# A change to a kernel

A Trainium2 kernel in Tile for eight cores. Each change is traced through the code before it is run; then its result is given, and at the end why.

## The inputs

From the reference program:

~~~python
kernel_name = 'mk_conv_preact_d2_conv_nhwc96_b5f0bb'
~~~

The reference program's inputs, by name, type and shape, before any split over the cores:

~~~text
x: bfloat16 [64, 56, 56, 96]
L0_conv_w_qkv: bfloat16 [96, 288]
L0_conv_b_qkv: bfloat16 [288]
L0_conv_rel_pos: bfloat16 [3, 169]
L0_conv_w_out: bfloat16 [96, 96]
L0_conv_b_out: bfloat16 [96]
L1_conv_in_proj_w: bfloat16 [384, 96]
L1_conv_conv_w: bfloat16 [192, 1, 3, 3]
L1_conv_conv_b: bfloat16 [192]
L1_conv_x_proj_weight: bfloat16 [4, 38, 192]
L1_conv_dt_projs_weight: bfloat16 [4, 192, 6]
L1_conv_dt_projs_bias: bfloat16 [4, 192]
L1_conv_A_logs: bfloat16 [768, 16]
L1_conv_Ds: bfloat16 [768]
L1_conv_ln_gamma: bfloat16 [192]
L1_conv_ln_beta: bfloat16 [192]
L1_conv_out_proj_w: bfloat16 [96, 192]
~~~

## The kernel

This version passes the check below. Parts that the changes do not touch are left out, as marked.

~~~python
import numpy as np
import concourse.bass as bass
import concourse.tile as tile
from concourse import mybir
F16, F32, BF = mybir.dt.float16, mybir.dt.float32, mybir.dt.bfloat16
AL = mybir.AluOpType
AF = mybir.ActivationFunctionType
AX = mybir.AxisListType
PSUM = bass.MemoryType.PSUM
NB = 8
HW = 3136
# ... lines 12 to 30 stand in the diff
            if i // 3 == j // 3:
                grp[i, j] = 1.0 / 3.0
# ... lines 33 to 49 stand in the diff
    nc.sync.dma_start(out=g.id16[:], in_=t_id[:, :])
    idf = wp.tile([128, 128], F32, name="idf")
# ... lines 52 to 59 stand in the diff
    nc.sync.dma_start(out=g.cen[:].rearrange("p a b -> p (a b)"), in_=t_cen[:, :])
    g.onesb = wp.tile([96, 96], BF, name="onesb")
    nc.vector.memset(g.onesb[:], 1.0)
    g.zero = wp.tile([128, 1], F32, name="zero")
    nc.vector.memset(g.zero[:], 0.0)
    g.eps5 = wp.tile([128, 1], F32, name="eps5")
    nc.vector.memset(g.eps5[:], 1e-5)
    with tc.tile_pool(name="setup", bufs=1) as sp, tc.tile_pool(name="setup_ps", bufs=2, space=PSUM) as pp:
        def load(name, shape, src, dtype=None):
            b = sp.tile(shape, BF, name=name + "_b")
            nc.sync.dma_start(out=b[:], in_=src)
            if dtype is None:
                return b
            return b
        with nc.allow_non_contiguous_dma(reason="small weights"):
            wq = load("wqkv", [96, 288], ins["L0_conv_w_qkv"][:, :])
            g.wqkv = wp.tile([96, 288], F16, name="wqkv")
            nc.vector.tensor_copy(g.wqkv[:], wq[:])
            wo = load("wout", [96, 96], ins["L0_conv_w_out"][:, :])
            g.wout = wp.tile([96, 96], F16, name="wout")
            nc.vector.tensor_copy(g.wout[:], wo[:])
            bq = load("bqkv", [96, 3], ins["L0_conv_b_qkv"][:].rearrange("(s c) -> c s", s=3))
            g.bqkv = wp.tile([96, 3], F32, name="bqkv")
            nc.vector.tensor_copy(g.bqkv[:], bq[:])
            g.bqs = wp.tile([96, 1], F32, name="bqs")
            nc.vector.tensor_scalar_mul(g.bqs[:], g.bqkv[:, 0:1], float(32 ** -0.5))
            bv16 = sp.tile([96, 1], F16, name="bv16")
            nc.vector.tensor_copy(bv16[:], g.bqkv[:, 2:3])
            bo = load("bout", [96, 1], ins["L0_conv_b_out"][:].rearrange("(c o) -> c o", o=1))
            pb = pp.tile([96, 1], F32, name="pb", tag="pp")
            nc.tensor.matmul(pb[:], g.wout[:], bv16[:], start=True, stop=True)
            g.bout = wp.tile([96, 1], F32, name="bout")
            nc.vector.tensor_tensor(g.bout[:], pb[:], bo[:], AL.add)
            rb = sp.tile([128, 3, 49], BF, name="rb")
            nc.vector.memset(rb[:], 0.0)
            rp = ins["L0_conv_rel_pos"][:, :]
            for half in range(2):
                for i in range(7):
                    for gg in range(3):
                        src = _ap(rp, 13 * i + 169 * gg, [[1, 7], [13, 7], [1, 7]])
                        p0 = half * 64 + i * 7
                        nc.scalar.dma_start(out=rb[p0:p0 + 7, gg, :].rearrange("p (a b) -> p a b", a=7), in_=src)
            g.relb = wp.tile([128, 3, 8, 49], BF, name="relb")
            for w in range(8):
                nc.vector.tensor_copy(g.relb[:, :, w, :], rb[:, :, ::-1])
            inw = load("inw", [96, 4, 96], ins["L1_conv_in_proj_w"][:, :].rearrange("(q p) c -> p q c", p=96))
            inw16 = sp.tile([96, 4, 96], F16, name="inw16")
            nc.vector.tensor_copy(inw16[:], inw[:])
            cw = load("cw", [96, 2, 9], ins["L1_conv_conv_w"][:, :, :, :].rearrange("(h p) o a b -> p h (o a b)", h=2))
            cwf = sp.tile([96, 2, 9], F32, name="cwf")
            nc.vector.tensor_copy(cwf[:], cw[:])
            g.wtap = wp.tile([96, 2, 9, 96], F16, name="wtap")
            g.wz = wp.tile([96, 2, 96], F16, name="wz")
            for hf in range(2):
                for tap in range(9):
                    sc = sp.tile([96, 96], F16, name="sc", bufs=2)
                    nc.vector.tensor_scalar_mul(sc[:], inw16[:, hf, :], cwf[:, hf, tap:tap + 1])
                    pt = pp.tile([96, 96], F16, name="pt", tag="pp")
                    nc.tensor.transpose(pt[:], sc[:], g.id16[0:96, 0:96])
                    nc.vector.tensor_copy(g.wtap[:, hf, tap, :], pt[:])
                pt = pp.tile([96, 96], F16, name="pt", tag="pp")
                nc.tensor.transpose(pt[:], inw16[:, 2 + hf, :], g.id16[0:96, 0:96])
                nc.vector.tensor_copy(g.wz[:, hf, :], pt[:])
            cb = load("cb", [96, 2], ins["L1_conv_conv_b"][:].rearrange("(h p) -> p h", h=2))
            g.convb = wp.tile([96, 2], F32, name="convb")
            nc.vector.tensor_copy(g.convb[:], cb[:])
            xp = load("xp", [38, 4, 192], ins["L1_conv_x_proj_weight"][:, :, :].rearrange("k c d -> c k d"))
            xp16 = sp.tile([38, 4, 192], F16, name="xp16")
            nc.vector.tensor_copy(xp16[:], xp[:])
            xbc = load("xbc", [32, 4, 192], ins["L1_conv_x_proj_weight"][:, 6:38, :].rearrange("k c d -> c k d"))
            xbc16 = sp.tile([32, 4, 192], F16, name="xbc16")
            nc.vector.tensor_copy(xbc16[:], xbc[:])
# ... lines 132 to 162 stand in the diff
            g.dsel = wp.tile([96, 2, 96], F16, name="dsel")
            for hf in range(2):
                nc.vector.tensor_scalar_mul(g.dsel[:, hf, :], g.id16[0:96, 0:96], dsum[:, hf:hf + 1])
            lg = load("lg", [96, 2], ins["L1_conv_ln_gamma"][:].rearrange("(h p) -> p h", h=2))
            lb = load("lb", [96, 2], ins["L1_conv_ln_beta"][:].rearrange("(h p) -> p h", h=2))
            g.lng = wp.tile([96, 2], F32, name="lng")
            g.lnb = wp.tile([96, 2], F32, name="lnb")
            nc.vector.tensor_copy(g.lng[:], lg[:])
            nc.vector.tensor_copy(g.lnb[:], lb[:])
            ow = load("ow", [96, 192], ins["L1_conv_out_proj_w"][:, :])
            ow16 = sp.tile([96, 192], F16, name="ow16")
            nc.vector.tensor_copy(ow16[:], ow[:])
            g.wop = wp.tile([96, 2, 96], F16, name="wop")
            for hf in range(2):
                pt = pp.tile([96, 96], F16, name="pt", tag="pp")
                nc.tensor.transpose(pt[:], ow16[:, hf * 96:hf * 96 + 96], g.id16[0:96, 0:96])
                nc.vector.tensor_copy(g.wop[:, hf, :], pt[:])
def _gn_coeffs(nc, g, sp, pp, mv, n):
    m2 = sp.tile([96, n, 2], F32, name="gn_m2", bufs=2)
    nc.vector.tensor_tensor(m2[:, :, 1], mv[:, :, 0], mv[:, :, 0], AL.mult)
    nc.vector.tensor_tensor(m2[:, :, 1], m2[:, :, 1], mv[:, :, 1], AL.add)
    nc.vector.tensor_copy(m2[:, :, 0], mv[:, :, 0])
    ps = pp
    nc.tensor.matmul(ps[:, 0:2 * n], g.grp[:], m2[:].rearrange("p n t -> p (n t)"), start=True, stop=True)
    gm = sp.tile([96, n, 2], F32, name="gn_gm", bufs=2)
    nc.vector.tensor_copy(gm[:].rearrange("p n t -> p (n t)"), ps[:, 0:2 * n])
    var = sp.tile([96, n], F32, name="gn_var", bufs=2)
    nc.vector.tensor_tensor(var[:], gm[:, :, 0], gm[:, :, 0], AL.mult)
    nc.vector.tensor_tensor(var[:], gm[:, :, 1], var[:], AL.subtract)
    nc.vector.tensor_scalar_max(var[:], var[:], 0.0)
    nc.scalar.activation(var[:], var[:], AF.Ln, bias=g.eps5[0:96, :])
    scl = sp.tile([96, n], F32, name="gn_scl", bufs=2)
    nc.scalar.activation(scl[:], var[:], AF.Exp, scale=-0.5)
    sh = sp.tile([96, n], F32, name="gn_sh", bufs=2)
    nc.vector.tensor_tensor(sh[:], gm[:, :, 0], scl[:], AL.mult)
    nc.vector.tensor_scalar_mul(sh[:], sh[:], -1.0)
    return scl, sh
def _attention(tc, x, g):
    nc = tc.nc
    with (
        tc.tile_pool(name="at1", bufs=1) as p1,
        tc.tile_pool(name="at2", bufs=2) as p2,
        tc.tile_pool(name="at_ps", bufs=2, space=PSUM) as psA,
        tc.tile_pool(name="at_psS", bufs=1, space=PSUM) as psS,
        tc.tile_pool(name="at_psT", bufs=1, space=PSUM) as psT,
    ):
# ... lines 209 to 215 left out
        for pr in range(4):
            xt = xts[0]
            for im in range(2):
                b = pr * 2 + im
                for i in range(7):
                    src = x[b, i * 8:(i + 1) * 8, :, :].rearrange("h (j w) c -> j h (w c)", w=8)
                    p0 = im * 64 + i * 7
                    nc.sync.dma_start(out=xt[p0:p0 + 7, :, :, :].rearrange("p h w c -> p h (w c)"), in_=src)
            xT = p2.tile([96, 2, 8, 8, 49], BF, name="xT")
            for hh in range(8):
                pt = psA.tile([96, 8, 128], BF, name="pt", tag="A")
# ... lines 227 to 233 left out
            mv = p2.tile([96, 2, 2], F32, name="mv")
            for im in range(2):
                st = p2.tile([96, 8, 6], F32, name="st")
# ... lines 237 to 246 left out
            for hh in range(8):
# ... lines 248 to 252 left out
                nc.scalar.activation(q[:].rearrange("p i w n -> p i (w n)"), pq[:, :, 0:392], AF.Identity,
                                     bias=g.bqs[:], scale=float(32 ** -0.5))
# ... lines 255 to 258 left out
                nc.scalar.activation(k[:].rearrange("p i w n -> p i (w n)"), pk[:, :, 0:392], AF.Identity,
                                     bias=g.bqkv[:, 1:2])
                pv = psA.tile([128, 2, 512], F32, name="pv", tag="A")
# ... lines 262 to 309 left out
                for par in range(2):
                    dst = oo[:].rearrange("p i (w r) n -> p r i w n", r=2)[:, par]
# ... lines 312 to 315 left out
                po = psA.tile([96, 2, 512], F32, name="po", tag="A")
                for im in range(2):
                    nc.tensor.matmul(po[:, im, 0:392], g.wout[:], oo[:, im].rearrange("p w n -> p (w n)"), start=True, stop=True)
                for im in range(2):
                    b = pr * 2 + im
                    for i in range(7):
                        nc.vector.scalar_tensor_tensor(
                            x2v[:, i, hh, :, :, b].rearrange("p j w -> p w j"),
                            po[:, im, 0:392].rearrange("p (w i j) -> p w i j", w=8, i=7)[:, :, i, :], g.bout[:],
                            xT[:, im, hh, :, :].rearrange("p w (i j) -> p w i j", i=7)[:, :, i, :], AL.add, AL.add)
def _norm(tc, g):
    nc = tc.nc
    xp = g.xp
    with (
        tc.tile_pool(name="cv1", bufs=1) as p1,
        tc.tile_pool(name="cv2", bufs=2) as p2,
        tc.tile_pool(name="cv_pg", bufs=1, space=PSUM) as pgp,
    ):
# ... lines 334 to 336 left out
        nc.gpsimd.memset(xp[:, 1:57, 57, :], 0.0)
        mv = p1.tile([96, 8, 2], F32, name="mv2")
        for b in range(8):
            st = p2.tile([96, 7, 6], F32, name="st2")
            for j in range(7):
                nc.vector.bn_stats(st[:, j, :], g.x2[:, j * 448:(j + 1) * 448, b])
            nc.vector.bn_aggr(mv[:, b, :], st[:])
        pg = pgp.tile([96, 16], F32, name="pg2")
        scl, sh = _gn_coeffs(nc, g, p1, pg, mv, 8)
        x2r = g.x2[:].rearrange("p (y x) b -> p y x b", y=56)
        for b in range(8):
            for (lo, hi) in ((0, 28), (28, 56)):
                nc.vector.tensor_scalar(xp[:, 1 + lo:1 + hi, 1:57, b], x2r[:, lo:hi, :, b],
                                        scl[:, b:b + 1], sh[:, b:b + 1], AL.mult, AL.add)
def _conv(tc, g):
    nc = tc.nc
    xp = g.xp
    with (
        tc.tile_pool(name="cv3", bufs=2) as p2,
        tc.tile_pool(name="cv_ps", bufs=2, space=PSUM) as ps,
    ):
        for r in range(0, 56, 2):
            for hf in range(2):
                pu = ps.tile([96, 2, 512], F32, name="pu", tag="pu")
                for rr in range(2):
                    for tap in range(9):
# ... lines 363 to 579 stand in the diff
                with nc.allow_non_contiguous_dma(reason="windows"):
# ... lines 581 to 592 stand in the diff
            _post(tc, g, dst)
def kernel(tc, ins, outs):
    from concourse.kernels.custom_comms import collective
    nc = tc.nc
    out = outs[0]
    mine = nc.dram_tensor("mine", [8, 56, 56, 96], BF)
    every = nc.dram_tensor("every", [64, 56, 56, 96], BF)
    _body(tc, ins, mine)
    collective(tc, "AllGather", AL.bypass, [list(range(8))], [mine[:, :, :, :]], [every[:, :, :, :]])
    for r in range(8):
        nc.sync.dma_start(out=out[r * 8:(r + 1) * 8], in_=every[r * 8:(r + 1) * 8])
~~~

## The check

Each version is built for the chip and then run in the instruction-level simulator with its race detector on. The run must end, and the outputs must be finite and agree with the reference within bounds. A version can fail by a data race, a semaphore race, a deadlock, NaN or inf, wrong values, a read of memory that it has not written, or a refusal by the build. The simulator fills memory that was never written with NaN and refuses most reads of bytes that still belong to an earlier tile. Tile gives a tile its slot at its first write; tiles of one tag take their slots in the order in which the code first writes them, while other ready work may be reordered; a deadlock over slots is found when the kernel is built.

## Change 1, to the kernel above

~~~diff
--- before.py
+++ after.py
@@ -12,19 +12,12 @@
 C = 96
 TC = 16
 NCH = HW // TC
-TB = TC * NB
+RW = 352
 def input_shard_spec():
     return {"x": (("core_a", "core_b", "hbm"), None, None, None)}
 def _ap(t, offset, dims):
     return bass.AP(tensor=t.tensor, offset=t.offset + offset, ap=[list(d) for d in dims])
 def _consts():
-    d = np.arange(96)
-    mask = np.zeros((96, 12, 8), np.float16)
-    mask[d, d % 12, d // 12] = 1
-    ysel = np.zeros((128, 12, 96), np.float16)
-    for p in range(128):
-        for g in range(12):
-            ysel[p, g, (p % 8) * 12 + g] = 1
     grp = np.zeros((96, 96), np.float32)
     for i in range(96):
         for j in range(96):
@@ -33,17 +26,20 @@
     cen = np.zeros((96, 2, 96), np.float16)
     cen[:, 0, :] = np.eye(96) - 1.0 / 192
     cen[:, 1, :] = -1.0 / 192
-    return mask, ysel, grp, cen
+    p = np.arange(128)
+    mc = np.zeros((128, 8, 16), np.float16)
+    for i in p:
+        mc[i, i % 8] = 1
+    return mc, grp, cen
 class Ctx:
     pass
 def _setup(tc, ins, g):
     nc = tc.nc
-    mask_np, ysel_np, grp_np, cen_np = _consts()
+    mc_np, grp_np, cen_np = _consts()
     wp = g.wp
     t_id = nc.inline_tensor(np.eye(128, dtype=np.float16), name="c_id")
     t_idf = nc.inline_tensor(np.eye(128, dtype=np.float32), name="c_idf")
-    t_mask = nc.inline_tensor(mask_np.reshape(96, 96), name="c_mask")
-    t_ysel = nc.inline_tensor(ysel_np.reshape(128, 12 * 96), name="c_ysel")
+    t_mc = nc.inline_tensor(mc_np.reshape(128, 128), name="c_mc")
     t_grp = nc.inline_tensor(grp_np, name="c_grp")
     t_cen = nc.inline_tensor(cen_np.reshape(96, 192), name="c_cen")
     g.id16 = wp.tile([128, 128], F16, name="id16")
@@ -52,8 +48,12 @@
     nc.sync.dma_start(out=idf[:], in_=t_idf[:, :])
     g.idb = wp.tile([128, 128], BF, name="idb")
     nc.vector.tensor_copy(g.idb[:], idf[:])
-    g.ysel = wp.tile([128, 12, 96], F16, name="ysel")
-    nc.sync.dma_start(out=g.ysel[:].rearrange("p a b -> p (a b)"), in_=t_ysel[:, :])
+    g.mc8 = wp.tile([128, 8, 8, 16], F16, name="mc8")
+    nc.vector.memset(g.mc8[:], 0.0)
+    for b in range(8):
+        nc.vector.memset(g.mc8[:, b, b, :], 1.0)
+    g.mc = wp.tile([128, 8, 16], F16, name="mc")
+    nc.sync.dma_start(out=g.mc[:].rearrange("p a b -> p (a b)"), in_=t_mc[:, :])
     g.grp = wp.tile([96, 96], F32, name="grp")
     nc.sync.dma_start(out=g.grp[:], in_=t_grp[:, :])
     g.cen = wp.tile([96, 2, 96], F16, name="cen")
@@ -132,31 +132,34 @@
             wdt = load("wdt", [96, 4, 2, 6], ins["L1_conv_dt_projs_weight"][:, :, :].rearrange("k (h p) r -> p k h r", h=2))
             wdt16 = sp.tile([96, 4, 2, 6], F16, name="wdt16")
             nc.vector.tensor_copy(wdt16[:], wdt[:])
-            g.wbc = wp.tile([96, 2, 4, 32], F16, name="wbc")
-            g.wdl = wp.tile([96, 4, 2, 192], F16, name="wdl")
+            g.wcat = wp.tile([97, 2, 896], F16, name="wcat")
+            nc.vector.memset(g.wcat[96:97], 0.0)
             for k in range(4):
                 wdtT = sp.tile([6, 192], F16, name="wdtT", bufs=2)
                 for hf in range(2):
                     pt = pp.tile([96, 32], F16, name="pt", tag="pp")
                     nc.tensor.transpose(pt[:], xbc16[:, k, hf * 96:hf * 96 + 96], g.id16[0:32, 0:32])
-                    nc.vector.tensor_copy(g.wbc[:, hf, k, :], pt[:])
+                    nc.vector.tensor_copy(g.wcat[0:96, hf, 768 + k * 32:800 + k * 32], pt[:])
                     pt2 = pp.tile([6, 96], F16, name="pt2", tag="pp")
                     nc.tensor.transpose(pt2[:], wdt16[:, k, hf, :], g.id16[0:96, 0:96])
                     nc.vector.tensor_copy(wdtT[:, hf * 96:hf * 96 + 96], pt2[:])
                 for hf in range(2):
                     pw = pp.tile([96, 192], F32, name="pw", tag="pp")
                     nc.tensor.matmul(pw[:], xp16[0:6, k, hf * 96:hf * 96 + 96], wdtT[:], start=True, stop=True)
-                    nc.vector.tensor_copy(g.wdl[:, k, hf, :], pw[:])
-            db = load("db", [96, 4, 2], ins["L1_conv_dt_projs_bias"][:, :].rearrange("k (h p) -> p k h", h=2))
-            g.dtb = wp.tile([96, 4, 2], F32, name="dtb")
-            nc.vector.tensor_copy(g.dtb[:], db[:])
+                    nc.vector.tensor_copy(g.wcat[0:96, hf, k * 192:k * 192 + 192], pw[:])
+            db = sp.tile([97, 768], BF, name="db")
+            nc.sync.dma_start(out=db[96:97, :], in_=ins["L1_conv_dt_projs_bias"][:, :].rearrange("(o k) d -> o (k d)", o=1))
+            nc.vector.tensor_copy(g.wcat[96:97, 0, 0:768], db[96:97, :])
             al = load("al", [96, 8, 16], ins["L1_conv_A_logs"][:, :].rearrange("(q p) n -> p q n", p=96))
             ea = sp.tile([96, 8, 16], F32, name="ea")
             nc.scalar.activation(ea[:], al[:], AF.Exp)
-            g.nega = wp.tile([96, 8, 16], F16, name="nega")
-            nc.vector.tensor_scalar_mul(g.nega[:], ea[:], -1.0)
-            g.msk = wp.tile([96, 12, 8], F16, name="msk")
-            nc.sync.dma_start(out=g.msk[:].rearrange("p a b -> p (a b)"), in_=t_mask[:, :])
+            nega = sp.tile([96, 8, 8, 16], F16, name="nega")
+            nc.vector.tensor_scalar_mul(nega[:], ea[:, :, None, :].to_broadcast([96, 8, 8, 16]), -1.0)
+            g.abc = wp.tile([128, 4, 192], F16, name="abc")
+            for q in range(8):
+                pa_ = pp.tile([128, 96], F32, name="pa_", tag="pp")
+                nc.tensor.matmul(pa_[:], nega[:, q].rearrange("p b n -> p (b n)"), g.id16[0:96, 0:96], start=True, stop=True)
+                nc.vector.tensor_copy(g.abc[:, q // 2, (q % 2) * 96:(q % 2) * 96 + 96], pa_[:])
             ds = load("ds", [96, 4, 2], ins["L1_conv_Ds"][:].rearrange("(k h p) -> p k h", k=4, h=2))
             dsum = sp.tile([96, 2], F32, name="dsum")
             nc.vector.reduce_sum(dsum[:], ds[:].rearrange("p k h -> p h k"), axis=AX.X)
@@ -363,217 +366,337 @@
                         dy, dx = tap // 3, tap % 3
                         nc.tensor.matmul(pu[:, rr, 0:448], g.wtap[:, hf, tap, :], xp[:, r + rr + dy, dx:dx + 56, :],
                                          start=tap == 0, stop=tap == 8)
-                nc.scalar.activation(g.u[:, hf, r * 56:(r + 2) * 56, :].rearrange("p (a t) b -> p a (t b)", a=2),
+                nc.scalar.activation(g.u[0:96, hf, r * 56:(r + 2) * 56, :].rearrange("p (a t) b -> p a (t b)", a=2),
                                      pu[:, :, 0:448], AF.Silu, bias=g.convb[:, hf:hf + 1])
-            sz = p2.tile([96, 2, 2, 448], F16, name="sz")
+            sz = p2.tile([96, 2, 8, 2, 56], F16, name="sz")
             for hf in range(2):
                 pz = ps.tile([96, 2, 512], F32, name="pz", tag="pu")
                 for rr in range(2):
                     nc.tensor.matmul(pz[:, rr, 0:448], g.wz[:, hf, :], xp[:, 1 + r + rr, 1:57, :], start=True, stop=True)
-                nc.scalar.activation(sz[:, hf], pz[:, :, 0:448], AF.Silu)
+                for rr in range(2):
+                    nc.scalar.activation(sz[:, hf, :, rr, :], pz[:, rr, 0:448].rearrange("p (t b) -> p b t", b=8), AF.Silu)
             nc.sync.dma_start(out=g.sz_d[:, :, r * 448:(r + 2) * 448],
-                              in_=sz[:].rearrange("p h a t -> p h (a t)"))
-def _perm(u, k, t0, n):
-    if k == 0:
-        return u[:, t0:t0 + n, :]
-    if k == 2:
-        a = HW - t0 - n
-        return u[:, a:a + n, :][:, ::-1, :]
-    uv = u.rearrange("p (h w) b -> p w h b", w=56)
-    if k == 1:
-        return uv[:, t0 // 56, :, :]
-    return uv[:, 55 - t0 // 56, ::-1, :]
+                              in_=sz[:].rearrange("p h b a t -> p h (b a t)"))
 def _proj(tc, g):
     nc = tc.nc
     with (
-        tc.tile_pool(name="pj", bufs=3) as p,
-        tc.tile_pool(name="pj_ps", bufs=3, space=PSUM) as ps,
-        tc.tile_pool(name="pj_bc", bufs=1, space=PSUM) as pb,
+        tc.tile_pool(name="pj", bufs=2) as p,
+        tc.tile_pool(name="pj_ps", bufs=4, space=PSUM) as ps,
+        tc.tile_pool(name="pj_px", bufs=3, space=PSUM) as psx,
     ):
-        for G in range(28):
-            bc = pb.tile([128, 2, 512], F32, name="bc")
+        for R in range(28):
+            dl = p.tile([112, 4, 8, 192], F16, name="dl")
+            du = p.tile([112, 4, 8, RW], F16, name="du")
+            for b in range(8):
+                lh = [g.u[0:97 - hi, hi, R * 112:R * 112 + 112, b] for hi in range(2)]
+                px = psx.tile([112, 320], F32, name="px")
+                for j in range(2):
+                    pd = ps.tile([112, 384], F32, name="pd")
+                    for hi in range(2):
+                        nc.tensor.matmul(pd[:], lh[hi], g.wcat[0:97 - hi, hi, j * 384:j * 384 + 384],
+                                         start=hi == 0, stop=hi == 1)
+                    nc.scalar.activation(dl[:, 2 * j:2 * j + 2, b, :], pd[:].rearrange("p (k d) -> p k d", k=2), AF.Softplus)
+                for hi in range(2):
+                    nc.tensor.matmul(px[:, 0:128], lh[hi], g.wcat[0:97 - hi, hi, 768:896], start=hi == 0, stop=hi == 1)
+                for hi in range(2):
+                    nc.tensor.matmul(px[:, 128 + hi * 96:224 + hi * 96], lh[hi][0:96], g.id16[0:96, 0:96], start=True, stop=True)
+                ut = p.tile([112, 192], F16, name="ut", bufs=3)
+                nc.vector.tensor_copy(ut[:], px[:, 128:320])
+                nc.scalar.copy(du[:, :, b, 192:224], px[:, 0:128].rearrange("p (k n) -> p k n", k=4))
+                nc.vector.tensor_tensor(du[:, 0:3, b, 0:192], dl[:, 0:3, b], ut[:, None, :].to_broadcast([112, 3, 192]), AL.mult)
+                nc.gpsimd.tensor_tensor(du[:, 3, b, 0:192], dl[:, 3, b], ut[:], AL.mult)
+                for kk, eng in ((0, nc.vector), (2, nc.gpsimd)):
+                    eng.tensor_tensor(du[:, kk:kk + 2, b, 224:352].rearrange("p k (b n) -> p k b n", b=8),
+                                      g.mc8[0:112, b, None].to_broadcast([112, 2, 8, 16]),
+                                      du[:, kk:kk + 2, b, None, 192:208].to_broadcast([112, 2, 8, 16]), AL.mult)
             for k in range(4):
-                for s in range(2):
-                    t0 = G * 112 + s * 56
-                    for hi in range(2):
-                        nc.tensor.matmul(bc[k * 32:k * 32 + 32, s, 0:448], g.wbc[:, hi, k, :], _perm(g.u[:, hi], k, t0, 56),
-                                         start=hi == 0, stop=hi == 1, tile_position=(0, k * 32))
-            bs = p.tile([128, 896], F16, name="bs")
-            nc.vector.tensor_copy(bs[:].rearrange("p (a t) -> p a t", a=2), bc[:, :, 0:448])
-            for k in range(4):
-                nc.sync.dma_start(out=g.bc_d[G * 7:G * 7 + 7, :, k, :].rearrange("c n t -> n c t"),
-                                  in_=bs[k * 32:k * 32 + 32].rearrange("p (c t) -> p c t", c=7))
-            for k in range(4):
-                for hf in range(2):
-                    pd = ps.tile([96, 2, 512], F32, name="pd")
-                    for s in range(2):
-                        t0 = G * 112 + s * 56
-                        for hi in range(2):
-                            nc.tensor.matmul(pd[:, s, 0:448], g.wdl[:, k, hi, hf * 96:hf * 96 + 96], _perm(g.u[:, hi], k, t0, 56),
-                                             start=hi == 0, stop=hi == 1)
-                    dl = p.tile([96, 2, 448], F16, name="dl")
-                    nc.scalar.activation(dl[:], pd[:, :, 0:448], AF.Softplus, bias=g.dtb[:, k, hf:hf + 1])
-                    du = p.tile([96, 2, 448], F16, name="du")
-                    for s in range(2):
-                        t0 = G * 112 + s * 56
-                        eng = nc.vector if s == 0 else nc.gpsimd
-                        eng.tensor_tensor(du[:, s].rearrange("p (t b) -> p t b", b=8), dl[:, s].rearrange("p (t b) -> p t b", b=8),
-                                          _perm(g.u[:, hf], k, t0, 56), AL.mult)
-                    nc.sync.dma_start(out=g.dl_d[G * 7:G * 7 + 7, :, k * 2 + hf, :].rearrange("c p t -> p c t"),
-                                      in_=dl[:].rearrange("p a t -> p (a t)").rearrange("p (c t) -> p c t", c=7))
-                    nc.sync.dma_start(out=g.du_d[G * 7:G * 7 + 7, k * 2 + hf].rearrange("c p t -> p c t"),
-                                      in_=du[:].rearrange("p a t -> p (a t)").rearrange("p (c t) -> p c t", c=7))
+                if k % 2 == 0:
+                    spans = [(0, 112, R * 112, 1)]
+                else:
+                    spans = [(0, 56, 2 * R, 56), (56, 112, 2 * R + 1, 56)]
+                for lo, hi_, p0, sw in spans:
+                    nc.sync.dma_start(out=_ap(g.dl_d[:, :, :, :], k * NB * HW * 192 + p0 * 192,
+                                              [[sw * 192, hi_ - lo], [HW * 192, 8], [1, 192]]), in_=dl[lo:hi_, k])
+                    nc.sync.dma_start(out=_ap(g.du_d[:, :, :, :], (k * HW + p0) * NB * RW,
+                                              [[sw * NB * RW, hi_ - lo], [1, 8 * RW]]), in_=du[lo:hi_, k].rearrange("p b c -> p (b c)"))
 def _scan(tc, g):
     nc = tc.nc
+    NG = TC // 4
+    nch = g.nch
+    ROW = NB * RW
+    PR = (0, 8, 32, 40)
     with (
         tc.tile_pool(name="sc1", bufs=1) as p1,
         tc.tile_pool(name="sc2", bufs=2) as p2,
-        tc.tile_pool(name="sc_ps", bufs=2, space=PSUM) as ps,
-        tc.tile_pool(name="sc_py", bufs=1, space=PSUM) as psy,
+        tc.tile_pool(name="sc3", bufs=3) as p3,
+        tc.tile_pool(name="sc_h", bufs=3, space=PSUM) as psh,
+        tc.tile_pool(name="sc_y", bufs=2, space=PSUM) as psy,
     ):
-        g.asel = p1.tile([96, 8, 12, 128], F16, name="asel")
-        for q in range(8):
-            for gg in range(12):
-                nc.gpsimd.tensor_tensor(
-                    g.asel[:, q, gg, :].rearrange("p (n e) -> p n e", n=16),
-                    g.nega[:, q, :, None].to_broadcast([96, 16, 8]),
-                    g.msk[:, gg, None, :].to_broadcast([96, 16, 8]), AL.mult)
-        h = [p1.tile([128, 48, TB], F16, name=f"h{j}") for j in range(2)]
-        for j in range(2):
-            nc.vector.memset(h[j][:, :, TB - 8:TB], 0.0)
-        for c in range(NCH):
-            dl = p2.tile([96, 8, TB], F16, name="dl")
-            nc.sync.dma_start(out=dl[:], in_=g.dl_d[c])
-            bb = p2.tile([128, 4, TB], F16, name="bb")
-            cc = p2.tile([128, 4, TB], F16, name="cc")
-            src = g.bc_d[c]
-            nc.sync.dma_start(out=bb[:].rearrange("p k t -> p (k t)"), in_=_ap(src, 0, [[4 * TB, 16], [0, 8], [1, 4 * TB]]))
-            nc.sync.dma_start(out=cc[:].rearrange("p k t -> p (k t)"), in_=_ap(src, 16 * 4 * TB, [[4 * TB, 16], [0, 8], [1, 4 * TB]]))
-            a = [p2.tile([128, 48, TB], F16, name=f"a{j}") for j in range(2)]
-            b = [p2.tile([128, 48, TB], F16, name=f"b{j}") for j in range(2)]
-            for j in range(2):
-                for q in range(4):
-                    kh = j * 4 + q
-                    src = g.du_d[c, kh]
-                    nc.sync.dma_start(out=b[j][:, q * 12:q * 12 + 12, :].rearrange("p g t -> p (g t)"),
-                                      in_=_ap(src, 0, [[0, 16], [12 * TB, 8], [1, 12 * TB]]))
-            for j in range(2):
-                for q in range(4):
-                    kh = j * 4 + q
-                    pp = ps.tile([128, 3, 512], F32, name="pp")
-                    for gg in range(12):
-                        nc.tensor.matmul(pp[:, gg // 4, (gg % 4) * TB:(gg % 4 + 1) * TB], g.asel[:, kh, gg, :], dl[:, kh, :],
-                                         start=True, stop=True)
-                    nc.scalar.activation(a[j][:, q * 12:q * 12 + 12, :].rearrange("p g t -> p (g t)"),
-                                         pp[:].rearrange("p a b -> p (a b)"), AF.Exp)
-            for j in range(2):
-                for kk in range(2):
-                    k = j * 2 + kk
-                    sl = b[j][:, kk * 24:kk * 24 + 24, :]
-                    nc.gpsimd.tensor_tensor(sl, sl, bb[:, None, k, :].to_broadcast([128, 24, TB]), AL.mult)
-            for t in range(TC):
-                cur = slice(t * 8, t * 8 + 8)
-                prv = slice(TB - 8, TB) if t == 0 else slice(t * 8 - 8, t * 8)
-                for j in range(2):
-                    nc.vector.tensor_tensor(h[j][:, :, cur], a[j][:, :, cur], h[j][:, :, prv], AL.mult)
-                for j in range(2):
-                    nc.vector.tensor_tensor(h[j][:, :, cur], h[j][:, :, cur], b[j][:, :, cur], AL.add)
-            for j in range(2):
-                for kk in range(2):
-                    k = j * 2 + kk
-                    nc.vector.tensor_tensor(a[j][:, kk * 24:kk * 24 + 24, :], h[j][:, kk * 24:kk * 24 + 24, :],
-                                            cc[:, None, k, :].to_broadcast([128, 24, TB]), AL.mult)
-            for hf in range(2):
-                py = psy.tile([96, 4, TB], F32, name=f"py{hf}")
-                for j in range(2):
-                    for gg in range(12):
-                        nc.tensor.matmul(py[:, 2 * j:2 * j + 2, :], g.ysel[:, gg, :],
-                                         a[j][:].rearrange("p (k g) t -> p k g t", k=2)[:, :, hf * 12 + gg, :],
-                                         start=gg == 0, stop=gg == 11)
-                ys = p2.tile([96, 4, TB], F16, name=f"ys{hf}")
-                nc.scalar.copy(ys[:, 0:2, :], py[:, 0:2, :])
-                nc.scalar.copy(ys[:, 2:4, :].rearrange("p k (t b) -> p k t b", b=8),
-                               py[:, 2:4, :].rearrange("p k (t b) -> p k t b", b=8)[:, :, ::-1, :])
-                t0 = c * TC
-                r0 = HW - t0 - TC
-                nc.sync.dma_start(out=g.y_d[:, 0, hf, t0 * 8:(t0 + TC) * 8], in_=ys[:, 0, :])
-                nc.sync.dma_start(out=g.y_d[:, 2, hf, r0 * 8:(r0 + TC) * 8], in_=ys[:, 2, :])
-                for k, s0 in ((1, t0), (3, r0)):
-                    yv = g.y_d[:, k, hf, :].rearrange("p (h w b) -> p w h b", w=56, b=8)
-                    i = 0
-                    while i < TC:
-                        w, hh = (s0 + i) // 56, (s0 + i) % 56
-                        n = min(TC - i, 56 - hh)
-                        nc.gpsimd.dma_start(out=yv[:, w, hh:hh + n, :], in_=ys[:, k, i * 8:(i + n) * 8].rearrange("p (t b) -> p t b", b=8))
-                        i += n
+        cz = [p1.tile([128, NG, 4, 2, 2, 64], F16, name=f"cz{i}") for i in range(2)]
+        for t in cz:
+            nc.gpsimd.memset(t[:], 0.0)
+        bbs = [p1.tile([64, 8 * NG, 8, 16], F16, name=f"bb{i}") for i in range(2)]
+        drs = [p1.tile([64, 8 * NG, 2, 192], F16, name=f"dr{i}") for i in range(2)]
+        for t in bbs + drs:
+            nc.gpsimd.memset(t[:], 0.0)
+        m0 = p1.tile([128, 4, 192], F16, name="m0")
+        nc.vector.memset(m0[:], 0.0)
+        CH = {}
+        def load2(c):
+            if c % 2 or c >= nch:
+                return []
+            o = CH[c]
+            todo = []
+            n2 = min(2, nch - c) * NG
+            o.du = p2.tile([128, 2 * NG, 224], F16, name="dut")
+            o.dr = drs[(c // 2) % 2]
+            o.bb = bbs[(c // 2) % 2]
+            for k in range(4):
+                off, sg = (k * HW + c * TC) * ROW, ROW
+                if k >= 2:
+                    off, sg = (k * HW + HW - 1 - c * TC) * ROW, -ROW
+                todo.append((o.dr[PR[k]:PR[k] + 8, 0:4 * n2, k % 2, :],
+                             _ap(g.du_d[:, :, :, :], off, [[RW, 8], [sg, 4 * n2], [1, 192]])))
+                todo.append((o.bb[PR[k]:PR[k] + 8, 0:4 * n2].rearrange("p t b n -> p t (b n)"),
+                             _ap(g.du_d[:, :, :, :], off + 224, [[RW, 8], [sg, 4 * n2], [1, 128]])))
+                off4 = off if k < 2 else off - 3 * ROW
+                todo.append((o.du[k * 32:k * 32 + 32, 0:n2],
+                             _ap(g.du_d[:, :, :, :], off4, [[RW, 32], [4 * sg, n2], [1, 224]])))
+            return todo
+        def issue(todo, n):
+            for out, in_ in todo[:n]:
+                nc.sync.dma_start(out=out, in_=in_)
+            del todo[:n]
+        def load(c):
+            o = Ctx()
+            CH[c] = o
+            o.ad = p3.tile([128, 4, TC, 192], F16, name="ad")
+            o.e = CH[c - c % 2]
+            for k in range(4):
+                pos = c * TC if k < 2 else HW - TC - c * TC
+                nc.sync.dma_start(out=o.ad[:, k].rearrange("p t d -> p (t d)"),
+                                  in_=_ap(g.dl_d[:, :, :, :], k * NB * HW * 192 + pos * 192, [[HW * 192, 8], [0, 16], [1, TC * 192]]))
+        def prep_masks(c):
+            o = CH[c]
+            du = o.e.du[:, (c % 2) * NG:(c % 2) * NG + NG]
+            cbd = p2.tile([128, NG, 8, 16], F16, name="cbd")
+            nc.vector.tensor_tensor(cbd[:], g.mc[:, None].to_broadcast([128, NG, 8, 16]),
+                                    du[:, :, None, 208:224].to_broadcast([128, NG, 8, 16]), AL.mult)
+            o.cbd = cbd
+            bc = p2.tile([128, NG, 16], F16, name="bcp")
+            nc.vector.tensor_tensor(bc[:], du[:, :, 192:208], du[:, :, 208:224], AL.mult)
+            o.cb = p2.tile([128, NG], F32, name="cbs")
+            nc.vector.reduce_sum(o.cb[:], bc[:], axis=AX.X)
+            o.dcb = p2.tile([128, NG, 128], F16, name="dcb")
+            for gi in range(NG):
+                nc.scalar.activation(o.dcb[:, gi], g.id16[:], AF.Copy, scale=o.cb[:, gi:gi + 1])
+        def prep_y(c, gi):
+            o = CH[c]
+            yc = psy.tile([128, 512], F32, name="yc")
+            nc.tensor.matmul(yc[:, 256:384], o.cbd[:, gi].rearrange("p b n -> p (b n)"), g.id16[:], start=True, stop=True)
+            nc.tensor.matmul(yc[:, 0:192], o.dcb[:, gi], o.e.du[:, (c % 2) * NG + gi, 0:192], start=True, stop=False)
+            z = cz[c % 2]
+            for k1 in range(2):
+                dst = z[:, gi, 0, 0, k1, :]
+                dst = _ap(dst, 32 * k1, [list(dst.ap[0]), [128, 2], [256 + 8, 4], [1, 8]])
+                nc.scalar.copy(dst, yc[:, 256:384].rearrange("p (k l j b) -> p k l j b", k=2, l=2, j=4)[:, :, k1])
+            return yc
+        def prodA(c, i):
+            o = CH[c]
+            if i % 2 == 0:
+                sl = o.ad[:, 0:2, i:i + 2, :]
+                nc.gpsimd.tensor_tensor(sl, sl, g.abc[:, 0:2, None, :].to_broadcast([128, 2, 2, 192]), AL.mult)
+            elif i % 4 == 1:
+                lo = TC - 3 - i
+                sl = o.ad[:, 2, lo + 1:lo + 4, :]
+                nc.gpsimd.tensor_tensor(sl, sl, g.abc[:, 2, None, :].to_broadcast([128, 3, 192]), AL.mult)
+                sl = o.ad[:, 2, lo, :]
+                nc.vector.tensor_tensor(sl, sl, g.abc[:, 2, :], AL.mult)
+            else:
+                lo = TC - 1 - i
+                sl = o.ad[:, 3, lo:lo + 4, :]
+                nc.vector.tensor_tensor(sl, sl, g.abc[:, 3, None, :].to_broadcast([128, 4, 192]), AL.mult)
+        def expA(c, gi, kk):
+            o = CH[c]
+            lo = gi * 4 if kk == 0 else TC - 4 - gi * 4
+            sl = o.ad[:, kk * 2:kk * 2 + 2, lo:lo + 4, :]
+            nc.scalar.activation(sl, sl, AF.Exp)
+        nst = nch * TC
+        Y, H, M = {}, {}, {}
+        def jk(s, k):
+            return (s % 4) if k < 2 else 3 - (s % 4)
+        def outer(s):
+            if s >= nst:
+                return
+            c, gi = s // TC, (s % TC) // 4
+            o = CH[c]
+            H[s] = [psh.tile([128, 512], F32, name=f"h{i}") for i in range(2)]
+            for q in range(2):
+                r0 = q * 32
+                nc.tensor.matmul(H[s][q][:, 0:384],
+                                 o.e.bb[r0:r0 + 32, s % (2 * TC)].rearrange("p b n -> p (b n)"),
+                                 o.e.dr[r0:r0 + 32, s % (2 * TC)].rearrange("p k d -> p (k d)"), start=True, stop=False, tile_position=(r0, 0))
+        def mul(s):
+            c, i = s // TC, s % TC
+            if s == 0:
+                M[s] = m0
+                return
+            o = CH[c]
+            m = p2.tile([128, 4, 192], F16, name="m", bufs=10)
+            M[s] = m
+            h = H.pop(s - 1)
+            ir = TC - 1 - i
+            nc.vector.tensor_tensor(m[:, 0:2], o.ad[:, 0:2, i, :], h[0][:, 0:384].rearrange("p (k d) -> p k d", k=2), AL.mult)
+            nc.vector.tensor_tensor(m[:, 2:4], o.ad[:, 2:4, ir, :], h[1][:, 0:384].rearrange("p (k d) -> p k d", k=2), AL.mult)
+        def ident(s):
+            for q in range(2):
+                nc.tensor.matmul(H[s][q][:, 0:384], g.id16[:], M[s][:, 2 * q:2 * q + 2].rearrange("p k d -> p (k d)"), start=False, stop=True)
+        def ymm(s):
+            c, gi = s // TC, (s % TC) // 4
+            yc = Y[s // 4]
+            for k in (0, 2, 1, 3):
+                r0 = k // 2 * 64
+                nc.tensor.matmul(yc[r0:r0 + 64, 0:192], cz[c % 2][:, gi, jk(s, k), k // 2, k % 2, :], M[s][:, k],
+                                 start=False, stop=s % 4 == 3 and k % 2 == 1, tile_position=(0, r0))
+            del M[s]
+        load(0)
+        issue(load2(0), 99)
+        load(1)
+        todo = []
+        for i in range(TC):
+            prodA(0, i)
+        for gi in range(NG):
+            expA(0, gi, 0)
+            expA(0, gi, 1)
+        prep_masks(0)
+        outer(0)
+        YS = {}
+        ET = mybir.EngineType
+        sched = tc.manual_schedule(engines={ET.PE, ET.DVE, ET.Activation, ET.Pool, ET.SP})
+        sched.__enter__()
+        def step(s):
+            c, i = s // TC, s % TC
+            live = s < nst
+            if live and i == 0 and c + 2 < nch:
+                load(c + 2)
+                todo.extend(load2(c + 2))
+            if live:
+                mul(s)
+                if c + 1 < nch:
+                    prodA(c + 1, i)
+                    if i == 9:
+                        prep_masks(c + 1)
+                if i >= 3:
+                    issue(todo, 1)
+                ident(s)
+                if s % 2 == 0:
+                    outer(s + 1)
+                    outer(s + 2)
+            if s % 2 == 1:
+                for y in (s - 3, s - 2):
+                    if 0 <= y < nst:
+                        ymm(y)
+            n = s // 4
+            if s % 4 == 0 and s < nst:
+                Y[n] = prep_y(n // NG, n % NG)
+            if s % 2 == 1 and c + 1 < nch and live:
+                expA(c + 1, i // 4, (i % 4) // 2)
+            if s % 4 == 2 and s >= 6:
+                gy = (s - 6) // 4
+                if gy < nst // 4:
+                    cy, gi = gy // NG, gy % NG
+                    if gi == 0:
+                        YS[cy] = p2.tile([128, NG, 192], F16, name="ys")
+                    ys = YS[cy]
+                    nc.scalar.copy(ys[:, gi, :], Y.pop(gy)[:, 0:192])
+                    if gi == NG - 1:
+                        YR = NB * 192
+                        for k in range(4):
+                            off, sg = (k * HW + cy * TC) * YR, 4 * YR
+                            if k >= 2:
+                                off, sg = (k * HW + HW - 4 - cy * TC) * YR, -4 * YR
+                            nc.sync.dma_start(out=_ap(g.y_d[:, :, :, :], off, [[192, 32], [sg, NG], [1, 192]]),
+                                              in_=ys[k * 32:k * 32 + 32])
+        for s in range(nst + 8):
+            step(s)
+        sched.__exit__(None, None, None)
 def _post(tc, g, dst):
     nc = tc.nc
     with (
-        tc.tile_pool(name="po", bufs=3) as p,
-        tc.tile_pool(name="po_ps", bufs=2, space=PSUM) as ps,
-        tc.tile_pool(name="po_p1", bufs=1, space=PSUM) as ps1,
+        tc.tile_pool(name="po", bufs=2) as p,
+        tc.tile_pool(name="po_a", bufs=2, space=PSUM) as psa,
+        tc.tile_pool(name="po_t", bufs=2, space=PSUM) as pst,
+        tc.tile_pool(name="po_f", bufs=2, space=PSUM) as psf,
     ):
-        for r in range(56):
-            cols = slice(r * 448, r * 448 + 448)
-            yy = p.tile([96, 4, 2, 448], F16, name="yy")
-            nc.sync.dma_start(out=yy[:], in_=g.y_d[:, :, :, cols])
-            sz = p.tile([96, 2, 448], F16, name="szp")
-            nc.sync.dma_start(out=sz[:], in_=g.sz_d[:, :, cols])
-            uu = p.tile([96, 2, 448], F16, name="uu")
-            nc.sync.dma_start(out=uu[:], in_=g.u_d[:, :, cols])
-            xx = p.tile([96, 448], BF, name="xx")
-            nc.sync.dma_start(out=xx[:], in_=g.x2_d[:, cols])
-            ysum = p.tile([96, 2, 448], F16, name="ysum")
-            pa = ps.tile([96, 2, 512], F32, name="pa", tag="pa")
-            for hf in range(2):
-                for k in range(4):
-                    nc.tensor.matmul(pa[:, hf, 0:448], g.id16[0:96, 0:96], yy[:, k, hf, :], start=k == 0, stop=False)
-                nc.tensor.matmul(pa[:, hf, 0:448], g.dsel[:, hf, :], uu[:, hf, :],
-                                 start=False, stop=True)
-            nc.scalar.copy(ysum[:], pa[:, :, 0:448])
-            pc = ps.tile([96, 2, 512], F32, name="pc", tag="pa")
-            for hf in range(2):
-                nc.tensor.matmul(pc[:, hf, 0:448], g.cen[:, 0, :], ysum[:, hf, :], start=True, stop=False)
-                nc.tensor.matmul(pc[:, hf, 0:448], g.cen[:, 1, :], ysum[:, 1 - hf, :], start=False, stop=True)
-            sq = p.tile([96, 2, 448], BF, name="sq")
-            nc.scalar.activation(sq[:], pc[:, :, 0:448], AF.Square)
-            pvv = ps1.tile([96, 448], F32, name="pvv")
-            for hf in range(2):
-                nc.tensor.matmul(pvv[:], g.onesb[:], sq[:, hf, :], start=hf == 0, stop=hf == 1)
-            lv = p.tile([96, 448], F32, name="lv")
-            nc.scalar.activation(lv[:], pvv[:], AF.Ln, bias=g.eps5[0:96, :], scale=1.0 / 192)
-            rstd = p.tile([96, 448], F32, name="rstd")
-            nc.scalar.activation(rstd[:], lv[:], AF.Exp, scale=-0.5)
-            yn = p.tile([96, 2, 448], F16, name="yn")
-            nc.vector.tensor_tensor(yn[:], pc[:, :, 0:448], rstd[:, None, :].to_broadcast([96, 2, 448]), AL.mult)
-            for hf in range(2):
-                nc.vector.tensor_scalar(yn[:, hf, :], yn[:, hf, :], g.lng[:, hf:hf + 1], g.lnb[:, hf:hf + 1], AL.mult, AL.add)
-            nc.vector.tensor_tensor(yn[:], yn[:], sz[:], AL.mult)
-            pf = ps1.tile([112, 4, 96], F32, name="pf")
-            for q in range(4):
-                qs = slice(q * 112, q * 112 + 112)
+        for R in range(28):
+            cols = slice(R * 896, R * 896 + 896)
+            yt = p.tile([112, 4, 8, 192], F16, name="yt")
+            for k in range(4):
+                if k % 2 == 0:
+                    spans = [(0, 112, R * 112, 1)]
+                else:
+                    spans = [(0, 56, 2 * R, 56), (56, 112, 2 * R + 1, 56)]
+                for lo, hi, p0, sw in spans:
+                    nc.sync.dma_start(out=yt[lo:hi, k].rearrange("p b d -> p (b d)"),
+                                      in_=_ap(g.y_d[:, :, :, :], (k * HW + p0) * NB * 192, [[sw * NB * 192, hi - lo], [1, NB * 192]]))
+            sz = p.tile([96, 2, 8, 112], F16, name="szp")
+            nc.sync.dma_start(out=sz[:].rearrange("p h b t -> p h (b t)"), in_=g.sz_d[:, :, cols])
+            uu = p.tile([96, 2, 112, 8], F16, name="uu")
+            nc.sync.dma_start(out=uu[:].rearrange("p h t b -> p h (t b)"), in_=g.u_d[:, :, cols])
+            xx = p.tile([96, 112, 8], BF, name="xx")
+            nc.sync.dma_start(out=xx[:].rearrange("p t b -> p (t b)"), in_=g.x2_d[:, cols])
+            o = p.tile([112, 8, 96], BF, name="o")
+            for h4 in range(2):
+                pa = psa.tile([112, 2, 512], F32, name="pa")
+                pv = [pa[:, i // 2, (i % 2) * 192:(i % 2) * 192 + 192] for i in range(4)]
+                st = p.tile([112, 4, 6], F32, name="st")
+                mv = p.tile([112, 4, 2], F32, name="mv")
+                for i in range(4):
+                    b = h4 * 4 + i
+                    for k in range(4):
+                        nc.tensor.matmul(pv[i], g.id16[0:112, 0:112], yt[:, k, b, :], start=k == 0, stop=False)
+                    for hf in range(2):
+                        nc.tensor.matmul(pv[i][:, hf * 96:hf * 96 + 96], uu[:, hf, :, b], g.dsel[:, hf, :], start=False, stop=hf == 1)
+                    nc.vector.bn_stats(st[:, i, :], pv[i])
+                    nc.vector.bn_aggr(mv[:, i, :], st[:, i, :])
+                rstd = p.tile([112, 4], F32, name="rstd")
+                nc.scalar.activation(rstd[:], mv[:, :, 1], AF.Ln, bias=g.eps5[0:112, :])
+                nc.scalar.activation(rstd[:], rstd[:], AF.Exp, scale=-0.5)
+                nm = p.tile([112, 4], F32, name="nm")
+                nc.vector.scalar_tensor_tensor(nm[:], mv[:, :, 0], -1.0, rstd[:], AL.mult, AL.mult)
+                yn = p.tile([112, 4, 192], F16, name="yn")
+                for i in range(4):
+                    nc.scalar.activation(yn[:, i], pv[i], AF.Identity, bias=nm[:, i:i + 1], scale=rstd[:, i:i + 1])
+                pt = pst.tile([96, 2, 4, 112], F16, name="pt")
+                for i in range(4):
+                    for hf in range(2):
+                        nc.tensor.transpose(pt[:, hf, i, :], yn[:, i, hf * 96:hf * 96 + 96], g.id16[0:112, 0:112])
+                yg = p.tile([96, 2, 4, 112], F16, name="yg")
                 for hf in range(2):
-                    nc.tensor.matmul(pf[:, q, :], yn[:, hf, qs], g.wop[:, hf, :], start=hf == 0, stop=False)
-                nc.tensor.matmul(pf[:, q, :], xx[:, qs],
-                                 g.idb[0:96, 0:96], start=False, stop=True)
-            o = p.tile([112, 4, 96], BF, name="o")
-            nc.vector.tensor_copy(o[:], pf[:])
-            for q in range(4):
-                nc.sync.dma_start(out=dst[:, r, q * 14:q * 14 + 14, :].rearrange("b w c -> w b c"), in_=o[:, q, :])
+                    nc.vector.tensor_scalar(yg[:, hf], pt[:, hf], g.lng[:, hf:hf + 1], g.lnb[:, hf:hf + 1], AL.mult, AL.add)
+                nc.vector.tensor_tensor(yg[:], yg[:], sz[:, :, h4 * 4:h4 * 4 + 4, :], AL.mult)
+                pf = psf.tile([112, 4, 96], F32, name="pf")
+                for i in range(4):
+                    b = h4 * 4 + i
+                    for hf in range(2):
+                        nc.tensor.matmul(pf[:, i, :], yg[:, hf, i, :], g.wop[:, hf, :], start=hf == 0, stop=False)
+                    nc.tensor.matmul(pf[:, i, :], xx[:, :, b], g.idb[0:96, 0:96], start=False, stop=True)
+                nc.scalar.copy(o[:, h4 * 4:h4 * 4 + 4, :], pf[:])
+            nc.sync.dma_start(out=dst[:, 2 * R:2 * R + 2, :, :].rearrange("b h w c -> (h w) b c"), in_=o[:])
 def _body(tc, ins, dst):
     nc = tc.nc
     g = Ctx()
+    g.nch = NCH
     g.sz_d = nc.dram_tensor("sz_d", [96, 2, HW * 8], F16)
-    g.dl_d = nc.dram_tensor("dl_d", [NCH, 96, 8, TB], F16)
-    g.du_d = nc.dram_tensor("du_d", [NCH, 8, 96, TB], F16)
-    g.bc_d = nc.dram_tensor("bc_d", [NCH, 32, 4, TB], F16)
-    g.y_d = nc.dram_tensor("y_d", [96, 4, 2, HW * 8], F16)
+    g.dl_d = nc.dram_tensor("dl_d", [4, NB, HW, 192], F16)
+    g.du_d = nc.dram_tensor("du_d", [4, HW, NB, RW], F16)
+    g.y_d = nc.dram_tensor("y_d", [4, HW, NB, 192], F16)
     g.u_d = nc.dram_tensor("u_d", [96, 2, HW * 8], F16)
     g.x2_d = nc.dram_tensor("x2_d", [96, HW * 8], BF)
     with tc.tile_pool(name="wp", bufs=1) as wp:
         g.wp = wp
         _setup(tc, ins, g)
-        with tc.tile_pool(name="xpp", bufs=1) as xpp:
+        with tc.tile_pool(name="xpp", bufs=1, side="right") as xpp:
             g.xp = xpp.tile([96, 58, 58, 8], F16, name="xp")
             with tc.tile_pool(name="x2p", bufs=1) as xp:
                 g.x2 = xp.tile([96, HW, 8], BF, name="x2")
@@ -581,12 +704,16 @@
                     _attention(tc, ins["x"], g)
                 nc.sync.dma_start(out=g.x2_d[:, :], in_=g.x2[:].rearrange("p t b -> p (t b)"))
                 _norm(tc, g)
-            with tc.tile_pool(name="up", bufs=1) as up:
-                g.u = up.tile([96, 2, HW, 8], F16, name="u")
-                _conv(tc, g)
-                for hf in range(2):
-                    nc.sync.dma_start(out=g.u_d[:, hf, :], in_=g.u[:, hf].rearrange("p t b -> p (t b)"))
-                _proj(tc, g)
+            up = tc.tile_pool(name="up", bufs=1)
+            upp = up.__enter__()
+            g.u = upp.tile([97, 2, HW, 8], F16, name="u")
+            nc.gpsimd.memset(g.u[96:97, 0].rearrange("p t b -> p (t b)"), 1.0)
+            _conv(tc, g)
+        for hf in range(2):
+            nc.sync.dma_start(out=g.u_d[:, hf, :], in_=g.u[0:96, hf].rearrange("p t b -> p (t b)"))
+        with nc.allow_non_contiguous_dma(reason="tokens"):
+            _proj(tc, g)
+        up.__exit__(None, None, None)
         with nc.allow_non_contiguous_dma(reason="columns"):
             _scan(tc, g)
         with nc.allow_non_contiguous_dma(reason="tokens"):
~~~

### Trace

1. The hunks in order.
 - Constants: `TB`, mask and ysel go; `RW = 352` and `mc` [128,8,16] arrive.
 - `_setup`: `g.mc8` [128,8,8,16], `g.mc`, `g.wcat` [97,2,896], `db` on partition 96, `nega` broadcast, `g.abc` [128,4,192].
 - `_conv`: `g.u[0:96]`; `sz` becomes batch-major.
 - `_proj`: token-major, with PSUM tags `pd` (4) and `px` (3).
 - `_scan`: rewritten under `manual_schedule`, with PSUM `h0`, `h1` (3 each) and `yc` (2).
 - `_post`: token-major, with PSUM `pa`, `pt`, `pf`.
 - `_body`: new DRAM shapes, `xpp` on the right side, `up` opened by hand.

2. Setup writers. `g.wcat[96:97]` is zeroed over both halves, then 0:768 of half 0 gets the bias. Rows 0:96 get columns k*192 (0..767) and 768+k*32 (768..895) for both hf. All 97x896 of half 0 and 96x896 of half 1 are written. Partition 96 is a quadrant start, so the copy `db[96:97]` to `wcat[96:97]` is legal. `db` is BF; the DMA presumes a bf16 source, as `load` does.

3. `abc`: lhsT `nega[:, q]` is [96,128] in (b n) order, rhs the identity, output [128,96]. So partition b*16+n holds -exp(A_log). q = 2k+h goes to `abc[:, k, h*96...]`; A_logs rows are k*192+h*96+p, so q//2 = k. Consistent. Does `pp` fit? Tag `pp` with two slots of at most 768 bytes.

4. SBUF around `_conv`. Per partition `xp` is 58*58*8*2 = 53824 bytes, `x2` 50176, `u` 100352. In conv: xp + u = 154176; `sz` is 2*1792*2 = 3584 bytes; plus wp. wp: id16 256, idf 512, idb 256, mc8 2048, mc 256, grp 384, cen 384, onesb 192, wqkv 576, wout 192, relb 2352, wtap 3456, wz 384, wcat 3584, abc 1536, dsel 384, wop 384 and small ones: about 18 KiB. The sum is near 176 KB of about 208 KiB. `_proj`: u 100352 + wp 18 KiB + 2*(dl 12288 + du 22528) = 69632 + ut 1152: about 190 KB against about 212,800 bytes. Fits.

5. Order of stack pools: `xpp` is on the right, so `up` opened inside it on the left can outlive it. `x2p` closes before `up` opens. `up` exits before `_scan`. The u_d DMA and `_proj` both read `g.u` first. Closed.

6. `_proj`, R=0, b=0. `lh[0] = g.u[0:97, 0, 0:112, 0]`, with row 96 set to 1 by the gpsimd memset; `lh[1]` has 96 rows. `pd` is 384 fp32 = 1536 bytes, one bank. `px` is 1280 bytes, one bank. Banks: 4+3 = 7. Within `px`, group 0:128 opens and closes, then 128:224 opens with start and 224:320 likewise. The PSUM page of the Trainium skill says a start clears bits, not data, over the bank; the first group is finished by then, so its data remain. Softplus now sees bias through row 96. wcat's partition 96 in the BC columns is zero, so B and C get no bias.

7. `du` columns: 0:192 du, 192:224 B and C, 224:352 B masked by batch. `g.mc8[0:112, b, None]` is [112,1,8,16], broadcast over two k. Written k: 0,1 by vector, 2,3 by gpsimd; du 0:3 by vector, 3 by gpsimd. All of SBUF, no gpsimd PSUM access. DRAM: `dl_d` [4,8,HW,192] offset k*8*HW*192+p0*192, steps token, batch. For k odd, partitions 0..55 are row 2R, and position w*56+2R: column-major order. Correct. For k=2 stored in forward order and read backwards by the scan; k=3 likewise.

8. Scan loads. `o.ad` for c: partitions (b 8, n 16 stride 0), TC*192 contiguous. k≥2 pos = HW-16-c*16, forward in memory, so index ir = 15-i. Good. `o.dr[PR[k]:PR[k]+8, 0:4*n2, k%2]`: partitions 0-7 for k=0 in column half 0, 8-15 for k=1 in half 1, 32-39, 40-47 for k=2,3. The rest stay zero from memset. `bb` at the same partitions; source [[RW,8],[sg,32],[1,128]]. Row b of a token starts at b*352; at +224 is B masked to batch b. So outer over 32 rows sums du_b times B at column (b n): correct, block diagonal in k through zeros in `dr`. NG = 4, 2*NG = 8, 8*NG = 32 steps; `s % 32` matches pairs of chunks.
 NCH = 196, even. `o.du[k*32...]`: partitions 32 = 4 tokens × 8 batch at [RW,32], because tokens are ROW = 8*RW apart; correct. For k≥2 off4 = off-3*ROW, ascending, so j = 3-(s%4), as `jk` says.

9. SBUF of the scan: cz 2*4*4*2*2*64*2 = 2*8192 = 16384; bbs 2*32*128*2 = 16384; drs 2*32*384*2 = 49152; m0 1536; dut 2*8*224*2 = 7168; ad 3*4*16*192*2 = 73728; cbd 2*1024; bcp 256; dcb 2*1024; m 10*1536 = 15360; ys 2*1536 = 3072. Total about 187 KB plus wp 18 KiB = about 205 KB. This needs bytes. Sum: 16384+16384+49152+1536+7168+73728 = 164352; +2048+256+32+2048+15360+3072 = 187168. wp: 256+512+256+2048+256+384+384+192+576+192+2352+3456+384+3584+1536+384+384 = 17136, plus about ten small tiles, padded to 32 bytes: about 320. Total 204624 against about 212,800: about 8 KB free.

10. PSUM of the scan: h0, h1 three each = 6, yc 2 = 8 banks. Exactly full.

11. Recurrence: outer(s) writes H[s] start=True; ident adds M[s] with stop; mul(s+1) reads H[s]. Step 0: mul(0) sets m0, ident(0), outer(1), outer(2). H lives: 0,1,2 in three slots. Step 1: mul(1) reads H[0]; ident(1). Step 2: mul(2) reads H[1], ident(2), outer(3), outer(4) reuse the slots of H0, H1, released by mul(1), mul(2), both earlier in order. No wait cycle. The last H (nst-1) is never popped; harmless. Is y for step s computed from M[s]+outer? y = C·(M) + (C·B) du, with `cb` times du through `dcb`. Consistent.

12. `ymm` timing: at s odd, y in s-3, s-2. s=3: ymm(0), ymm(1); Y[0] made at step 0. s=5: ymm(2), ymm(3) completes group 0; copied at s=6. Y[1] made at s=4, Y[2] at s=8, after pop at 6. Two slots suffice. m lifetime: three steps, 10 buffers. cz[c%2] overwritten at c+2: by then old reads are done.
 `yc`: matmul 256:384 with start, then 0:192 with start (clears bits only), z copy reads 256:384 while the next accumulation comes in order. The y matmuls go to row halves 0:64, 64:128, and bits were set by the full-height matmul. `stop` on k odd.

13. cz addressing: shape [NG,4,2,2,64], strides gi 1024, j 256, kpair 128, k1 64. dst at k1 offset plus 32*k1, steps [128,2] kpair, [256+8,4] j, [1,8] b. Column 32*k1+8*j+b within 64: row r0+32*k1+8j+b, matching du partition k*32+j*8+b for k = 2l+k1. The source `(k l j b)` with k=2,l=2 indexed `[:, :, k1]`: k-pair, l=k1. Correct. cbd's column is partition-of-output (b n), and transposed yields C masked at (b n) rows, token columns. Correct.

14. load2 overwrite: at c+2 even, `bbs[(c//2)%2]` with (c+2)//2 goes to the other buffer, last used by chunks c-2, c-1. Outer of c-1 ended before; ymm of s-3 uses cz and M only. `dut` p2 two slots likewise. 12 DMAs issued from i=3 to 15, one each: 13 slots. prep_masks(c+2) runs at chunk c+1, i=9; done. outer(s+2) at s with i=14 of odd chunk is later still.
 `ad` for c+2 in 3 slots: reuses c-1's, whose last mul was step s-1. Fine.

15. prodA coverage, chunk c+1: even i covers k 0,1 at i,i+1. i=1: lo=12, k=2 13..15 gpsimd, 12 vector. i=3: lo=12, k=3 12..15. i=5: lo=8; i=15: lo=0. All covered. expA at odd i: gi=i//4, kk=(i%4)//2: i=1 kk=0 reads k 0,1 at 0..3, but prodA at i=0 covers only 0,1; tokens 2,3 are multiplied at i=2.

16. That suspicion needs the exact trip: `expA(c + 1, i // 4, (i % 4) // 2)` at i=1 gives gi=0, kk=0, lo=0, positions 0..3. prodA(c+1,2) runs at the next step, in code order after the Exp. So positions 2,3 get exp(delta) and then multiplied by A, in place. Tile orders by program order, so no race; value is A·exp(δ) rather than exp(A·δ). At i=3: kk=1, lo=12, k 2,3 at 12..15: done at i=1 and i=3, correct. At i=5: gi=1, positions 4..7; 4,5 done at i=4, 6,7 at i=6: again late.

17. Does the sequence matter from the first chunk? Chunk 0 runs all prodA first, so it is right; from chunk 1 on, for k=0,1, half the tokens have decay A·exp(δ), with A = -exp(A_log) negative and possibly of large magnitude. With n up to 16 in a usual A_log, |decay| exceeds 1 and the state can grow geometrically.

18. Growth: if |A| ~ 1..16 and exp(δ) > 1, two of four tokens multiply by up to -16 or more; the other two by exp(Aδ). For small δ the product over 3120 tokens overflows fp16 `m` and then fp32 to inf, and inf minus inf gives NaN. If A_log is small random, |A|≈1, exp(δ) with δ≈0.7 gives 2, and exp(-0.7)≈0.5: product per four tokens about 1. The input statistics are not printed, so finite or infinite is undecided, but the values are wrong either way.

19. Post, briefly: `pv[i]` pairs share a bank, each group complete before the next opens, with sub-column accumulation `stop=hf == 1`. PSUM pa 4 + pt 2 + pf 2 = 8 banks. No fault there.

20. Forecast: the Exp ahead of half its products in directions 0 and 1 is certain on every schedule. The remaining choice is between overflow and finite error; with sizes of A as in ordinary state-space initialisation the growth would reach inf, while random small A leaves finite errors. The pace of decay with A near -1 keeps it bounded, and wrong finite values are a little likelier.

Verdict before the run: it gives wrong values (chance of passing: 4 in 100).

### Result

The version produced NaN or inf.

~~~text
concourse.bass_interp.WorkerFailure: Worker process crashed during simulation: 1 (exit code 1), 2 (exit code 1), 3 (exit code 1), 4 (exit code 1), 5 (exit code 1), 6 (exit code 1), 7 (exit code 1), 8 (exit code 1)
Worker 1 raised bass_rust.NonfiniteError: m_14092 has 614 nonfinite elements, 1.2491861979166665%
(The other workers' errors are in this exception's `raised`, and on stderr.)
~~~

## Trying a fix

Step 16 found it: `expA` on directions 0 and 1 precedes half of `prodA`'s products. The message's 614 nonfinite elements at 1.2492% imply 49152, half of an `m` tile, as one `mul` instruction writes. Both Exps must follow step i % 4 == 3's `prodA`; `prodA` itself is complete.

~~~diff
--- before.py
+++ after.py
@@ -600,6 +600,7 @@
             if s % 4 == 0 and s < nst:
                 Y[n] = prep_y(n // NG, n % NG)
-            if s % 2 == 1 and c + 1 < nch and live:
-                expA(c + 1, i // 4, (i % 4) // 2)
+            if i % 4 == 3 and c + 1 < nch and live:
+                expA(c + 1, i // 4, 0)
+                expA(c + 1, i // 4, 1)
             if s % 4 == 2 and s >= 6:
                 gy = (s - 6) // 4
~~~

At i = 3, 7, 11 and 15 the four positions of directions 0 and 1 were finished one step earlier, and those of 2 and 3 in the same step's `prodA`. Each slice still gets one Exp, before the next chunk reads it, and no tile or byte is added. The queue order changes a little without forming a cycle. The remaining risk is a fault in `_post` or an fp16 error bound that the NaN hid. Chance of passing: 85 in 100.

The patched version passed the check.

The run confirms that with both Exps at `i % 4 == 3` the whole version passes, so no second fault in `_scan` or `_post` fails this check; the patched version was not run on a chip. The patch cures the fault. The words "Both Exps must follow step i % 4 == 3's `prodA`" ask for more than is needed: the Exp of directions 0 and 1 has only to follow the `prodA` of `i % 4 == 2`, and that of directions 2 and 3 already stood after the `prodA` of `i % 4 == 3`. The patch gives up one Exp every second step: two now stand together in every fourth. Issuing the direction 0 and 1 products a step earlier, before `expA`, would be another place to mend.

## Why change 1 failed

The rule is the code's own: `ad` must hold exp(delta·A) when `mul` reads it, so every position's product with `g.abc` has to come before its one Exp in program order. Tile keeps the order in which the two are written and cannot know that it is the wrong one. Before the change A was a factor inside the matmuls with `g.asel`, and one Exp read the PSUM tile `pp` after all twelve of them, so no product could come after its Exp.

On a chip the harm would be the same, not run: the product and the Exp are ordered as written, so the decay is wrong there too.

The trace in hindsight. Steps 15 to 17 reached the cause. The miss is in steps 18 and 20: "random small A leaves finite errors" and "The pace of decay with A near -1 keeps it bounded" were assumed from one point, a = |A| = 1, where the four-token product is exactly 1 for equal deltas.

For equal deltas the four tokens multiply the state by a²·exp(2·delta·(1−a)). With a = 1.1 and delta = 0.7 that is 1.21·exp(−0.14), about 1.05, and 780 groups follow chunk 0 (3120 tokens / 4), so growth is about exp(39), far beyond fp16. The state grows wherever ln(a) exceeds delta·(a − 1), which for delta below 1 begins just above a = 1, and it decays where ln(a) is less, as for a below 1 at such a delta. `al` holds a separate value for every row and state, and one state that grows at such a rate is enough for an inf. That was reason to prefer overflow to a finite error, though the inputs are not printed.

A smaller slip: step 4 writes "2*1792*2 = 3584 bytes"; 1792 elements of 2 bytes are 3584 per buffer, 7168 for the two. It changes no verdict. The trace named no second fault, and the patched version passed without another repair.

To carry over. When a product and an in-place Exp are spread over steps of a pipelined scan, list for each Exp which positions earlier steps have already multiplied. If a decay factor is wrong, compute its product over the full sequence at several values before calling the error finite.
